# A change to a kernel

A Trainium2 kernel in raw Bass. Each change is traced through the code before it is run; then its result is given, and at the end why.

## The inputs

The reference program's inputs, by name, type and shape:

~~~text
x: float32 [64, 128, 256]
adj: float32 [64, 128, 128]
L0_gnn_Wq: float32 [256, 256]
L0_gnn_bq: float32 [256]
L0_gnn_Wk: float32 [256, 256]
L0_gnn_bk: float32 [256]
L0_gnn_Wv: float32 [256, 256]
L0_gnn_bv: float32 [256]
L0_gnn_Wo: float32 [256, 256]
L0_gnn_bo: float32 [256]
L0_gnn_g1: float32 [256]
L0_gnn_b1: float32 [256]
L0_gnn_g2: float32 [256]
L0_gnn_b2: float32 [256]
L0_gnn_Wf1: float32 [256, 1024]
L0_gnn_bf1: float32 [1024]
L0_gnn_Wf2: float32 [1024, 256]
L0_gnn_bf2: float32 [256]
L1_gnn_W1: float32 [256, 256]
L1_gnn_a_src1: float32 [8, 32]
L1_gnn_a_dst1: float32 [8, 32]
L1_gnn_g1: float32 [256]
L1_gnn_b1: float32 [256]
L1_gnn_W2: float32 [256, 256]
L1_gnn_a_src2: float32 [1, 256]
L1_gnn_a_dst2: float32 [1, 256]
L1_gnn_g2: float32 [256]
L1_gnn_b2: float32 [256]
~~~

## The kernel

This version passes the check below. Parts that the changes do not touch are left out, as marked.

~~~python
from contextlib import ExitStack
import concourse.bass as bass
from concourse import mybir
F32 = mybir.dt.float32
F32R = mybir.dt.float32r
ALU = mybir.AluOpType
ACT = mybir.ActivationFunctionType
AX = mybir.AxisListType.X
P = 128
D = 256
KT = D // P
G = 4
W4 = G * P
H = 8
HD = D // H
HA = HD + 1
FF = 4 * D
FT = FF // P
LOGIT_SCALE = HD ** -0.5
LOG_3_4 = -0.2876820724517809
EXP_LIMIT = 66.0
AVW = 96
ROWS = 40
TROW = 96
def wait_for(eng, sem, value):
    if isinstance(value, int) and value <= 0:
        return
    eng.wait_ge(sem, value)
def build(nc, x, adj, wq, bq, wk, bk, wv, bv, wo, bo, g1, b1, g2, b2, wf1, bf1, wf2, bf2,
          w1, as1, ad1, lg1, lb1, w2, as2, ad2, lg2, lb2, out):
    NG = x.shape[0]
    NC = NG // G
    assert x.shape[1:] == (P, D) and NC >= 4 and NC % 2 == 0
    ctx = ExitStack()
    with ctx:
        def sb(name, shape, dt=F32):
            return ctx.enter_context(nc.sbuf_tensor(name, shape, dt))
        def sem(name):
            return ctx.enter_context(nc.semaphore(name))
        def psum(name):
            return ctx.enter_context(nc.psum_tensor(name, [P, 512], F32))
        base_of_x = (nc.sbuf_base + 31) // 32 * 32
        x_all = sb("x_all", [P, NG * D])
        adj_in = [sb(f"adj_in{r}", [P, G, P]) for r in range(2)]
        ident = sb("ident", [P, P])
        neg_half = sb("neg_half", [P, G])
        zero_g = sb("zero_g", [P, G])
        eps_l0 = sb("eps_l0", [P, G])
        eps_l1 = sb("eps_l1", [P, G])
        whl = {}
        for name, kt, n in (("wq", KT, D), ("wk", KT, D), ("wv", KT, D), ("wf1", KT, FF),
                            ("wf2", FT, D), ("w1", KT, D), ("w2", KT, D), ("wst1", KT, P), ("wst2", KT, P)):
            whl[name] = [sb(f"{name}_{part}", [P, kt, n], F32R) for part in ("hi", "lo")]
        wo_sb = sb("wo_sb", [P, KT, D])
        bo_bc, bf2_bc, c1_bc, c2_bc = (sb(n, [P, D]) for n in ("bo_bc", "bf2_bc", "c1_bc", "c2_bc"))
        warm = sb("warm", [P, G])
        cols = sb("cols", [P, 40])
        bcol = sb("bcol", [P, 14])
        sel = sb("sel", [P, H, P], F32R)
# ... lines 60 to 65 stand in the diff
        mv = sb("mv", [P, G, 2])
        ve = sb("ve", [P, G])
        rstd = sb("rstd", [P, G])
        neg_mr = sb("neg_mr", [P, G])
        xn = sb("xn", [P, G, D])
        xh = sb("xh", [P, KT, W4], F32R)
        xl = sb("xl", [P, KT, W4], F32R)
        REGION = 58 * 1024
        base_of_region = (nc.sbuf_base + 31) // 32 * 32
        sb("region", [P, REGION // 4 + 8])
        def overlay(base, limit):
            at = [base]
            def alloc(name, shape, dt=F32):
                t = nc.alloc_sbuf_tensor_at(name, shape, dt, offset=at[0])
                n = 4
                for d in shape[1:]:
                    n *= d
                at[0] += (n + 31) // 32 * 32
                assert at[0] <= limit, name
# ... lines 85 to 95 left out
        wag = o("wag", [P, 2, 2, KT, H])
        wst = o("wst", [P, 2, KT, P])
        wc = o("wc", [P, 2, KT, ROWS])
        grp = o("grp", [ROWS, 16])
# ... lines 100 to 103 left out
        v_sb = [o(f"v{r}", [P, G * H * HA]) for r in range(2)]
# ... lines 105 to 119 left out
        hb = [o(f"hb{r}", [P, G * H * HA + AVW - HA]) for r in range(2)]
        bq_sb = [o(f"bqs{r}", [P, G, 24]) for r in range(2)]
        rp = [o(f"rp{r}", [P, W4], F32R) for r in range(2)]
        tmx = o("tmx", [24, G])
        tms = o("tms", [ROWS, G])
        u_sb = o("u_sb", [ROWS, W4])
        rb = o("rb", [P, W4])
        pp = [o(f"pp{r}", [P, G, P]) for r in range(2)]
        o_sb = o("o_sb", [P, G, H * HA])
# ... lines 129 to 131 left out
        F = [psum("F0"), psum("F1")]
        BK = ctx.enter_context(nc.psum_tensor("BK", [P, 6, 512], F32))
        LE = BK[:, 0:4, :].rearrange("p r (q n) -> p r q n", n=P)
        O_ps = BK[:, 4, 0:H * HA].rearrange("p (h c) -> p h c", c=HA)
        D_O = (3, 4, 5, 3)
        def head_out(bank, h):
            return BK[:, bank, h * HA:h * HA + AVW]
        def head_in(t, g, h):
            return t[:, (g * H + h) * HA:(g * H + h) * HA + AVW]
        AT_ps = BK[:, 4, 0:D]
        WO_ps = BK[:, 5, 0:D]
        w_in = [sem("w_in_qkvo"), sem("w_in_ff"), sem("w_in_l1"), sem("w_in_cols"), sem("w_in_rows")]
        s_ident = sem("s_ident")
        setup_dve = sem("setup_dve")
        setup_pe = sem("setup_pe")
        setup_act = sem("setup_act")
        setup_pool = sem("setup_pool")
        s_clear = sem("s_clear")
        x_in = [sem("x_in0"), sem("x_in1")]
        adj_ld = [sem("adj_ld0"), sem("adj_ld1")]
        ln_st, ln_mv, ln_ve, ln_rs, ln_xn, ln_t, ln_xh, ln_xl = (
            sem(n) for n in ("ln_st", "ln_mv", "ln_ve", "ln_rs", "ln_xn", "ln_t", "ln_xh", "ln_xl"))
        ln_mr = sem("ln_mr")
        ln_nm = sem("ln_nm")
        adj_t = sem("adj_t")
        sp_gates = sem("sp_gates")
        a_et, a_ft, a_qk, a_qkev, a_v, a_vev = (sem(n) for n in ("a_et", "a_ft", "a_qk", "a_qkev", "a_v", "a_vev"))
        a_l, a_nm, a_e, a_tt, a_pt, a_o, a_rs, a_ri, a_att, a_at, a_ac, a_wo, a_x = (
            sem(n) for n in ("a_l", "a_nm", "a_e", "a_tt", "a_pt", "a_o", "a_rs", "a_ri", "a_att", "a_at", "a_ac",
                             "a_wo", "a_x"))
        a_xb = sem("a_xb")
        b_xb = sem("b_xb")
        c_xb, d_xb = sem("c_xb"), sem("d_xb")
# ... lines 165 to 171 stand in the diff
        C_START, Y_START = 1, 16
        CA, CB, CC, CD = 0, NC, 2 * NC, 3 * NC
        EPS = {CA: eps_l0, CB: eps_l0, CC: eps_l1, CD: eps_l1}
        def nm_count(c, first):
            return c if first == CA else c - (CC - NC)
        def xs(i, g):
            return x_all[:, bass.ds((i * G + g) * D, D)]
        def chunks(eng, step, n=NC):
            for i in range(2):
                step(i, 0, i)
            with eng.Fori(1, n // 2 - 1) as t:
                step(t * 2, t, 0)
# ... lines 184 to 189 stand in the diff
        setup_at = {}
        block = ctx.enter_context(nc.Block())
        small_cols = [(b1, 0), (bq, 2), (bk, 4), (bv, 6), (g1, 8), (g2, 10), (b2, 12), (bf1, 14),
                      (lb1, 22), (lg1, 24), (lb2, 26), (lg2, 28)]
        @block.vector
        def _(dve):
            def stats(c, i, g):
                dve.bn_stats(st[:, g, :], xs(i, g)).then_inc(ln_st, 1)
            def aggr(c):
                for g in range(G):
                    dve.bn_aggr(mv[:, g, :], st[:, g, :]).then_inc(ln_mv, 1)
            def normalise(c, i, graphs=range(G)):
                dve.wait_ge(ln_rs, c + 1)
                wait_for(dve, ln_t, c * KT)
                for g in graphs:
                    dve.tensor_scalar(xn[:, g, :], xs(i, g), mv[:, g, 0:1], rstd[:, g:g + 1],
                                      ALU.subtract, ALU.mult).then_inc(ln_xn, 1)
            def ln_lo(c):
                for kt in range(KT):
                    dve.wait_ge(ln_xh, c * KT + kt + 1)
                    dve.tensor_tensor(xl[:, kt, :], F[kt][:], xh[:, kt, :].bitcast(F32), ALU.subtract).then_inc(ln_xl, 1)
            steps = [0]
            def done(ins):
                steps[0] += 1
                ins.then_inc(setup_dve, 1)
            def settle():
                dve.wait_ge(setup_dve, steps[0])
            def split(name, gain_at):
                hi, lo, w = whl[name][0], whl[name][1], stage[name]
                kts = w.shape[1]
                for kt in range(kts):
                    if gain_at is None:
                        done(dve.tensor_copy(hi[:, kt, :], w[:, kt, :]))
                    else:
                        done(dve.tensor_scalar(hi[:, kt, :], w[:, kt, :], cols[:, gain_at + kt:gain_at + kt + 1], None, ALU.mult))
                settle()
                for kt in range(kts):
                    if gain_at is None:
                        done(dve.tensor_tensor(lo[:, kt, :], w[:, kt, :], hi[:, kt, :].bitcast(F32), ALU.subtract))
                    else:
                        done(dve.scalar_tensor_tensor(out=lo[:, kt, :], in0=w[:, kt, :], scalar=cols[:, gain_at + kt:gain_at + kt + 1],
                                                      in1=hi[:, kt, :].bitcast(F32), op0=ALU.mult, op1=ALU.subtract))
            for n in range(2):
                done(dve.memset(wst[:, n], 0.0))
                done(dve.memset(wc[:, n], 0.0))
                done(dve.memset(wa[:, n], 0.0))
            done(dve.memset(exp_bias[:], LOG_3_4 - 1.0))
# ... lines 237 to 249 left out
            done(dve.tensor_tensor(bcol[:, 0:4], BK[:, 4, 0:4], cols[:, 2:6], ALU.add))
            done(dve.tensor_tensor(bv_col[:], BK[:, 4, 4:6], cols[:, 6:8], ALU.add))
            settle()
            done(dve.tensor_scalar(bcol[:, 0:2], bcol[:, 0:2], LOGIT_SCALE, None, ALU.mult))
            setup_at["projections"] = steps[0]
            def setup_rows():
                for n, b in enumerate((bv_col[:], cols[:, 22:24], cols[:, 26:28])):
                    done(dve.tensor_copy(b_wide[n][:], b.unsqueeze(2).to_broadcast([P, KT, P])))
                dve.wait_ge(s_ident, 6)
                done(dve.tensor_reduce(grp[:], ident[0:ROWS, :].rearrange("p (a b) -> p a b", b=8), AX, ALU.add))
                done(dve.tensor_tensor(sel[:], ident[:, 0:H].unsqueeze(2).to_broadcast([P, H, P]),
                                       ident[:, 32:32 + H].unsqueeze(2).to_broadcast([P, H, P]), ALU.add))
                done(dve.tensor_copy(sel_d[:], ident[:, 0:1].to_broadcast([P, P])))
                settle()
                done(dve.tensor_tensor(grp[:, 8:9], grp[:, 0:1], grp[:, 4:5], ALU.add))
                done(dve.tensor_tensor(grp[:, 9:10], grp[:, 1:2], grp[:, 2:3], ALU.add))
                settle()
                done(dve.tensor_tensor(sgn[:], grp[:, 8:9], grp[:, 9:10], ALU.subtract))
# ... lines 268 to 273 stand in the diff
                    w = stage[name]
                    for side in range(2):
                        settle()
                        done(dve.tensor_tensor(prod[:], w[:], a_bc[2 * layer + side][:].unsqueeze(1).to_broadcast([P, KT, D]), ALU.mult))
                        settle()
                        done(dve.tensor_reduce(wa[:, layer, side, :, 0:heads], prod[:].rearrange("p k (h d) -> p k h d", h=heads), AX, ALU.add))
                    settle()
                    for side in range(2):
# ... lines 282 to 289 stand in the diff
                    hi, lo = whl[f"wst{layer + 1}"]
                    done(dve.tensor_copy(hi[:], wst[:, layer]))
                    settle()
                    done(dve.tensor_tensor(lo[:], wst[:, layer], hi[:].bitcast(F32), ALU.subtract))
                setup_at["rows"] = steps[0]
            def setup_biases():
                dve.wait_ge(setup_pe, 2)
# ... lines 297 to 303 stand in the diff
            def a_ft_out(i, par):
                dve.wait_ge(a_et, i + 1)
                f = ft_sb[par][:].rearrange("p g n -> p (g n)")
                dve.scalar_tensor_tensor(out=f, in0=F[0][:], scalar=1.0 / 3.0, in1=f, op0=ALU.add, op1=ALU.mult).then_inc(a_ft, 1)
            def a_max(sp, half):
                if half == 0:
                    dve.wait_ge(a_l, sp + 1)
                dve.tensor_reduce(nmx[:, half * H:(half + 1) * H].rearrange("p (r q) -> p r q", r=2), LE[:, 2 * half:2 * half + 2],
                                  AX, ALU.max, negate=True).then_inc(a_nm, 1)
            def a_pt_out(sp, par, pp, r):
                dve.wait_ge(a_tt, sp * 4 + (r + 1))
                f = ft_sb[par][:, 2 * pp:2 * pp + 2, :].unsqueeze(2).to_broadcast([P, 2, KT, P])
                dve.tensor_tensor(pt_sb[pp][:, 4 * r:4 * r + 4, :].rearrange("p (g t) n -> p g t n", t=KT),
                                  LE[:, r].rearrange("p (g t) n -> p g t n", t=KT), f, ALU.mult).then_inc(a_pt, 1)
            def a_norm(s):
                dve.wait_ge(a_o, s + 1)
                dve.tensor_scalar(rsum[:], O_ps[:, :, HD], 1e-6, None, ALU.max).then_inc(a_rs, 1)
# ... lines 321 to 324 left out
                dve.tensor_tensor(att[:].rearrange("p (h d) -> p h d", d=HD), O_ps[:, :, 0:HD],
                                  rinv[:].unsqueeze(2).to_broadcast([P, H, HD]), ALU.mult).then_inc(a_att, 1)
            def a_resid(i, g, s):
                dve.wait_ge(a_wo, s + 1)
                dve.wait_ge(a_xb, i * G + g + 1)
                dve.tensor_tensor(xs(i, g), WO_ps, xs(i, g), ALU.add).then_inc(a_x, 1)
# ... lines 331 to 334 left out
                        dve.wait_ge(a_x, G)
                    elif par == 0:
                        dve.wait_ge(x_in[1], (half + 1) * 16)
                    else:
                        dve.wait_ge(x_in[0], (half + 2) * 16)
                for n in graphs:
                    stats(i + CA + 1, 0 if final else i + 1, n)
            def a_step(i, half, par):
                first, tail = (isinstance(i, int) and i == n for n in (0, NC))
                for pp in range(2):
                    s, sp = i * G + (2 * pp - G), i * 2 + (pp - 2)
                    back = not (isinstance(s, int) and s < 2)
                    old = not (isinstance(s, int) and s < 3)
                    if not first:
                        a_max(sp, 0)
                    if pp == 0:
# ... lines 351 to 367 stand in the diff
                        a_norm(s - 1)
                    if not first:
                        a_pt_out(sp, 1 - par, pp, 2)
                        a_pt_out(sp, 1 - par, pp, 3)
                    if pp == 0 and not tail:
                        a_stats(i, half, par, (2, 3))
                        dve.wait_ge(ln_st, (i + CA + 2) * G)
                    if back:
                        a_resid(*((i - 2, 2) if pp == 0 else (i - 1, 0)), s - 2)
                    if pp == 0 and not tail:
                        aggr(i + CA + 1)
                if first:
                    setup_biases()
            chunks(dve, a_step)
            a_step(NC, NC // 2, 0)
            a_norm(NG - 2)
            a_resid(NC - 1, 1, NG - 3)
            a_norm(NG - 1)
            a_resid(NC - 1, 2, NG - 2)
            a_resid(NC - 1, 3, NG - 1)
            def b_step(i, half, par):
# ... lines 389 to 394 left out
                    dve.tensor_tensor(gl[:, f, :], gf[f % 2][:], gh[:, f, :].bitcast(F32), ALU.subtract).then_inc(b_gl, 1)
                    if f == 0:
                        dve.wait_ge(*((b_x, G) if final else (a_x, (i + 2) * G)))
                    if f < 2:
                        stats(i + CB + 1, nxt, 2 * f)
                        stats(i + CB + 1, nxt, 2 * f + 1)
                    if f == 2:
                        aggr(i + CB + 1)
                    if f == 4:
                        normalise(i + CB + 1, nxt)
                ln_lo(i + CB + 1)
                for g in range(G):
                    dve.wait_ge(b_o, i * G + g + 1)
                    dve.wait_ge(b_xb, i * G + g + 1)
                    dve.tensor_tensor(xs(i, g), BK[:, 4 + g % 2, 0:D], xs(i, g), ALU.add).then_inc(b_x, 1)
            chunks(dve, b_step)
# ... lines 411 to 443 stand in the diff
                    dve.wait_ge(*((c_x, C_START + G) if final else (b_x, (i + 2) * G)))
                for g in graphs:
                    stats(i + CC + 1, 0 if final else i + 1, g)
            def rows_max_and_aggr(i, first):
                more = not (isinstance(i, int) and i == NC - 1 and first == CD)
                if more:
                    dve.wait_ge(ln_st, (i + first + 2) * G)
                rows_max(i + (first - CC))
                if more:
                    aggr(i + first + 1)
            def c1_front(i, par, h):
                if h == 1:
                    if not (isinstance(i, int) and i == 0):
                        ln_lo(i + CC)
                    next_stats(i, (0, 1))
                if h == 2:
                    next_stats(i, (2, 3))
                if h == 3:
                    rows_max_and_aggr(i, CC)
# ... lines 463 to 469 stand in the diff
            def c_scale(i, par, h):
                dve.wait_ge(c_bc, i * H + h + 1)
                dve.wait_ge(c_gt, i + 1)
                wait_for(dve, c_o, i * H + (h - 1))
                for g in range(G):
                    r = dve.scalar_tensor_tensor(out=pp[h % 2][:, g, :], in0=BK[:, h % 2, g * P:(g + 1) * P],
                                                 scalar=bq_sb[par][:, g, 16 + h:17 + h], in1=gt_sb[par][:, g, :],
                                                 op0=ALU.max, op1=ALU.mult)
                r.then_inc(c_pp, 1)
            def c_recip(i):
                dve.wait_ge(c_ev, i * G + G)
                wait_for(dve, c_att, i * G + C_START)
                dve.reciprocal(crec[:], o_sb[:].rearrange("p g (h c) -> p g h c", c=HA)[:, :, :, HD]).then_inc(c_rec, 1)
            def c1_step(i, half, par):
                back = not (isinstance(i, int) and i == 0)
                for h in range(H):
                    if back:
                        c_scale(i - 1, 1 - par, h)
                    c1_front(i, par, h)
                    if h == 1 and back and not (isinstance(i, int) and i == 1):
                        c_recip(i - 2)
            dve.wait_ge(b_x, NG)
            dve.memset(tms[:], 0.0).then_inc(c_zero, 1)
            dve.memset(rb[:], 0.0).then_inc(c_zero, 1)
            for r in range(2):
                dve.memset(hb[r][:, G * H * HA:], 0.0).then_inc(c_zero, 1)
                dve.memset(rp[r][:].bitcast(F32), 0.0).then_inc(c_zero, 1)
            dve.wait_ge(c_zero, 6)
            chunks(dve, c1_step)
            for h in range(H):
                c_scale(NC - 1, (NC - 1) % 2, h)
                if h == 0:
# ... lines 502 to 507 stand in the diff
                for g in range(G):
                    dve.scalar_tensor_tensor(out=pp[0][:, g, :], in0=BK[:, 0, g * P:(g + 1) * P],
                                             scalar=bq_sb[par][:, g, 16:17], in1=gt_sb[par][:, g, :],
                                             op0=ALU.max, op1=ALU.mult).then_inc(d_pp, 1)
            def d_recip(i, g):
                dve.wait_ge(d_o, i * G + g + 1)
                dve.reciprocal(crec[:, g, 0:1], BK[:, D_O[g], D:D + 1]).then_inc(d_rec, 1)
            def d_norm(i, half, par, g):
                if g == 0:
                    dve.wait_ge(y_out[par], half * 16 + Y_START)
                dve.wait_ge(d_rec, i * G + g + 1)
                dve.wait_ge(d_xb, i * G + g + 1)
                dve.scalar_tensor_tensor(out=y_sb[par][:, g, :], in0=BK[:, D_O[g], 0:D], scalar=crec[:, g, 0:1],
                                         in1=xs(i, g), op0=ALU.mult, op1=ALU.add).then_inc(d_y, 1)
            def c2_step(i, half, par):
# ... lines 523 to 526 left out
                    d_scale(i - 1, 1 - par)
                if more:
                    for g in range(2 if back else 0, G):
                        if not back and g == 0:
                            dve.wait_ge(c_x, C_START + NG)
                        stats(i + CD + 1, i + 1, g)
                rows_max_and_aggr(i, CD)
                rows_exponent(i + NC, 1)
                for g in range(3):
                    if back:
                        d_recip(i - 1, g)
                prev = (i - 1, half - (1 - par), 1 - par)
                if more:
                    normalise(i + CD + 1, i + 1, (3,))
                if back:
                    d_norm(*prev, 0)
# ... lines 543 to 549 stand in the diff
                    d_recip(i - 1, 3)
                    d_norm(*prev, 3)
                if early:
                    stats(i + CD + 2, i + 2, 1)
            chunks(dve, c2_step)
            d_scale(NC - 1, 1)
            for g in range(G):
                d_recip(NC - 1, g)
                d_norm(NC - 1, NC // 2 - 1, 1, g)
        @block.sync
        def _(sp):
            def gate(sem, value):
                if isinstance(value, int) and value <= 0:
                    return
                sp.wait_ge(sem, value)
                sp.sem_inc(sp_gates, 1)
# ... lines 566 to 617 left out
        def _(pool):
# ... lines 619 to 630 left out
            def add_bias(i, first, bias, signal):
                for g in range(G):
                    pool.wait_ge(ln_xn, (i + first) * G + G)
                    pool.tensor_tensor(xs(i, g), xs(i, g), bias[:], ALU.add).then_inc(signal, 1)
            def setup_gains():
                pool.wait_ge(w_in[2], 32)
                pool.wait_ge(w_in[1], 32)
                for name, gain_at in FF_L1:
                    if gain_at is not None:
                        w = stage[name]
                        pool.tensor_tensor(scaled[name][:], w[:],
                                           cols[:, gain_at:gain_at + KT].unsqueeze(2).to_broadcast([P, KT, w.shape[2]]),
                                           ALU.mult).then_inc(setup_pool, 1)
# ... lines 644 to 650 left out
            def rstd_of(c, eps):
                pool.wait_ge(ln_mv, c * G + G)
                pool.tensor_tensor(ve[:], mv[:, :, 1], eps[:], ALU.add).then_inc(ln_ve, 1)
                pool.wait_ge(ln_ve, c + 1)
                pool.tensor_tensor(rstd[:], ve[:], neg_half[:], ALU.pow).then_inc(ln_rs, 1)
            def neg_mean_of(c, first):
                pool.wait_ge(ln_rs, c + 1)
                pool.tensor_tensor(ve[:], mv[:, :, 0], rstd[:], ALU.mult).then_inc(ln_mr, 1)
# ... lines 659 to 664 left out
            for first, last in ((CA, NC - 1), (CB, NC - 1), (CC, NC - 1), (CD, NC - 1)):
# ... lines 666 to 688 left out
                def rows_lo(e, par):
                    pool.wait_ge(c_rp, e + 1)
                    pool.tensor_tensor(rp[par][32:40, :], rb[32:40, :], rp[par][32:40, :].bitcast(F32), ALU.subtract).then_inc(c_lo, 1)
                    pool.wait_ge(c_lo, e + 1)
                def residual(i):
                    for g in range(G):
                        pool.wait_ge(c_rec, i + 1)
                        wait_for(pool, c_x, i * G + C_START)
                        pool.tensor_tensor(atc[:, g, :].rearrange("p (h d) -> p h d", d=HD),
                                           o_sb[:, g, :].rearrange("p (h c) -> p h c", c=HA)[:, :, 0:HD],
                                           crec[:, g, :].unsqueeze(2).to_broadcast([P, H, HD]), ALU.mult).then_inc(c_att, 1)
                    for g in range(G):
                        pool.wait_ge(c_xb, i * G + g + 1)
                        pool.wait_ge(c_att, i * G + g + 1 + C_START)
                        pool.tensor_tensor(xs(i, g), atc[:, g, :], xs(i, g), ALU.add).then_inc(c_x, 1)
# ... lines 704 to 708 left out
        def _(act):
            for vec, at in small_cols:
                n = vec.shape[0] // P
                with nc.allow_non_contiguous_dma("a vector as columns"):
                    act.dma_start(cols[:, at:at + n], vec.rearrange("(k p) -> p k", p=P)).then_inc(w_in[3], 16)
# ... lines 714 to 717 left out
            def setup_hi():
                act.wait_ge(setup_pool, 3)
                act.wait_ge(w_in[1], 32)
                for name, gain_at in FF_L1:
                    act.activation(whl[name][0][:], (stage if gain_at is None else scaled)[name][:], ACT.Copy).then_inc(setup_act, 1)
            def ln_hi(c):
                for kt in range(KT):
                    act.wait_ge(ln_t, c * KT + kt + 1)
                    act.activation(xh[:, kt, :], F[kt][:], ACT.Copy).then_inc(ln_xh, 1)
            def a_adj(i, par):
                act.wait_ge(adj_t, i + 1)
                act.activation(ft_sb[par][:].rearrange("p g n -> p (g n)"), F[0][:], ACT.Exp,
                               bias=exp_bias[:, 0:1], scale=2.0).then_inc(a_et, 1)
            def a_qk_out(i, par, n):
                dst = (q_sb, k_sb)[n // 2][par][:, n % 2, :]
                act.wait_ge(a_qk, i * 4 + n + 1)
                act.activation(dst, F[(n + 1) % 2][:], ACT.Identity, bias=bcol[:, n:n + 1],
                               scale=LOGIT_SCALE if n < 2 else 1.0).then_inc(a_qkev, 1)
            def a_v_out(i, par, n):
                act.wait_ge(a_v, i * 2 + n + 1)
                for e in range(2):
                    r = act.activation(v_sb[par][:, (2 * n + e) * H * HA:(2 * n + e + 1) * H * HA].rearrange("p (h c) -> p h c", c=HA)[:, :, 0:HD],
                                       F[1 - n][:, e * D:(e + 1) * D].rearrange("p (h c) -> p h c", c=HD), ACT.Copy)
                r.then_inc(a_vev, 1)
            def a_exps(sp, r):
                if r % 2 == 0:
                    act.wait_ge(a_nm, sp * 2 + (r // 2 + 1))
                for q in range(4):
                    j = 4 * r + q
                    e = act.activation(e_sb[:, j, :], LE[:, r, q, :], ACT.Exp, bias=nmx[:, j:j + 1], scale=1.0)
                e.then_inc(a_e, 1)
            def a_att_copy(s):
                act.wait_ge(a_at, s + 1)
                wait_for(act, a_wo, s)
                act.activation(att_t[:], AT_ps, ACT.Copy).then_inc(a_ac, 1)
            def normalise(i, first, graphs):
# ... lines 754 to 762 left out
                for g in graphs:
                    act.activation(xn[:, g, :], xs(nxt, g), ACT.Identity, scale=rstd[:, g:g + 1],
                                   bias=neg_mr[:, g:g + 1]).then_inc(ln_xn, 1)
# ... lines 766 to 814 left out
            def b_step(i, half, par):
                for f in range(FT):
                    act.wait_ge(b_h, i * FT + f + 1)
                    if f == 0:
                        wait_for(act, b_o, i * G)
                    wait_for(act, b_gl, i * FT + (f - 1))
                    act.activation(gf[f % 2][:], BK[:, f % 4, :], ACT.Gelu, bias=bcol[:, 6 + f:7 + f])
                    act.activation(gh[:, f, :], BK[:, f % 4, :], ACT.Gelu, bias=bcol[:, 6 + f:7 + f]).then_inc(b_gh, 1)
                ln_hi(i + CB + 1)
            act.activation(warm[:], zero_g[:], ACT.Gelu)
            act.wait_ge(a_x, NG)
            chunks(act, b_step)
            act.activation(warm[:], zero_g[:], ACT.Exp)
            def c_front(i, par, first):
                c = i + first
                if not (isinstance(c, int) and c == CC):
                    ln_hi(c)
                if first == CD and not (isinstance(i, int) and i == 0):
                    d_hb(i - 1, 1 - par, 1)
# ... lines 834 to 852 stand in the diff
                act.wait_ge(c_h, e * 2 + 1 + n)
                for g in range(2 * n, 2 * n + 2):
                    r = act.activation(hb[par][:, g * (D + 1):g * (D + 1) + D],
                                       BK[:, 1 + n, (g % 2) * D:(g % 2 + 1) * D],
                                       ACT.Copy, scale=bq_sb[par][:, g, 8:9])
                r.then_inc(c_hb, 1)
            act.wait_ge(c_zero, 6)
            def c_out_copy(i):
                wait_for(act, c_att, i * G + C_START)
                for g in range(G):
                    act.wait_ge(c_o, (i + 1) * H)
                    act.activation(o_sb[:, g, :], BK[:, 2 + g, 0:H * HA], ACT.Copy).then_inc(c_ev, 1)
            def c1_step(i, half, par):
                if not (isinstance(i, int) and i < 2):
                    c_out_copy(i - 2)
                c_front(i, par, CC)
# ... lines 869 to 877 left out
        def _(pe):
# ... lines 879 to 882 left out
            def wide(dst, name, at):
                hi, lo = whl[name]
                for kt in range(KT):
                    r = three(dst, hi[:, kt, at:at + P], lo[:, kt, at:at + P], xh[:, kt, :], xl[:, kt, :], kt == 0, kt == KT - 1)
# ... lines 887 to 895 left out
            def ln_turn(c):
                pe.wait_ge(ln_xn, c * G + G)
                for kt in range(KT):
                    for g in range(G):
                        r = pe.transpose(F[kt][:, g * P:(g + 1) * P], xn[:, g, kt * P:(kt + 1) * P], ident[:])
                    r.then_inc(ln_t, 1)
            def bias_column(w, m, width, b_at, rows, col):
                for kt in range(KT):
                    r = pe.matmul(BK[0:rows, 4, col:col + 1], w[:, kt, m:m + width], cols[:, b_at + kt:b_at + kt + 1],
# ... lines 905 to 912 left out
            def setup_biases():
# ... lines 914 to 918 left out
                for layer, b_at in ((0, 22), (1, 26)):
                    bias_column(wc[:, layer], 0, ROWS, b_at, ROWS, 14 + layer)
                for n, (dst, name) in enumerate(((BK[:, 3, 0:D], "wo"), (BK[:, 5, 0:D], "w1"), (BK[:, 5, D:2 * D], "w2"))):
# ... lines 922 to 926 left out
            def a_proj(i, n):
                wait_for(pe, *(((ln_xl, (i + CA) * KT + 2)), (a_ft, i + 1), (a_qkev, i * 4 + 1), (a_qkev, i * 4 + 2))[n])
                wide(F[(n + 1) % 2][:], ("wq", "wk")[n // 2], (n % 2) * P).then_inc(a_qk, 1)
            def a_vproj(i, g):
                n, e = g // 2, g % 2
                pe.wait_ge(a_qkev, i * 4 + 3 + n)
                r = tall(F[1 - n][:, e * D:(e + 1) * D], "wv", g, e == 0)
                if e == 1:
                    r.then_inc(a_v, 1)
            def adj_turn(c, half, par, first):
# ... lines 937 to 939 left out
                for g in range(G):
                    r = pe.transpose(F[0][:, g * P:(g + 1) * P], adj_in[par][:, g, :], ident[:])
                r.then_inc(adj_t, 1)
            def a_logits(sp, i, par, pp):
                pe.wait_ge(a_qkev, i * 4 + 4)
                wait_for(pe, a_pt, sp * 4)
                for g in range(2):
                    n = slice((2 * pp + g) * P, (2 * pp + g + 1) * P)
                    for t in range(KT):
                        for r in range(4):
                            rows = slice(r * HD, (r + 1) * HD)
                            m = pe.matmul(LE[:, r, 2 * g + t, :], q_sb[par][rows, t, n], k_sb[par][rows, t, n],
                                          start=True, stop=True, tile_position=(r * HD, 0))
# ... lines 953 to 958 left out
            def a_av(s, sp, i, par, pp, g):
# ... lines 960 to 962 left out
                for h in range(H):
                    j, at = 4 * (h % 4) + 2 * g + h // 4, ((2 * pp + g) * H + h) * HA
                    for c in range(4):
                        rows = slice(c * HD, (c + 1) * HD)
                        m = pe.matmul(O_ps[rows, h, :], pt_sb[pp][:, j, rows], v_sb[par][:, at:at + HA],
                                      start=True, stop=True, tile_position=(0, c * HD))
# ... lines 969 to 980 left out
            def a_step(i, half, par):
                first, tail = (isinstance(i, int) and i == n for n in (0, NC))
                for pp in range(2):
                    s, sp = i * G + (2 * pp - G), i * 2 + (pp - 2)
                    back = not (isinstance(s, int) and s < 2)
                    old = not (isinstance(s, int) and s < 3)
# ... lines 987 to 996 left out
                    if old:
# ... lines 998 to 1046 left out
            def b_step(i, half, par):
                pe.wait_ge(ln_xl, (i + CB) * KT + 2)
                for f in range(FT):
                    wait_for(pe, b_gh, i * FT + (f - 3))
                    wide(BK[:, f % 4, :], "wf1", f * P).then_inc(b_h, 1)
                ln_turn(i + CB + 1)
                hi, lo = whl["wf2"]
                for g in range(G):
                    dst = BK[:, 4 + g % 2, 0:D]
                    n = slice(g * P, (g + 1) * P)
                    wait_for(pe, b_x, i * G + (g - 1))
                    for f in range(FT):
                        pe.wait_ge(b_gl, i * FT + f + 1)
                        pe.matmul(dst, gh[:, f, n], hi[:, f, :], start=(f == 0), stop=False)
                        pe.matmul(dst, gl[:, f, n], hi[:, f, :], start=False, stop=False)
                        r = pe.matmul(dst, gh[:, f, n], lo[:, f, :], start=False, stop=(f == FT - 1))
                    r.then_inc(b_o, 1)
            pe.wait_ge(a_x, NG)
            pe.wait_ge(setup_act, setup_act_steps)
            pe.wait_ge(setup_pool, setup_pool_steps)
            chunks(pe, b_step)
            def c_turn(i, first):
                c, e = i + first, i + (first - CC)
                if isinstance(c, int) and c == CC:
                    return
# ... lines 1072 to 1078 stand in the diff
                hi, lo = whl[("wst1", "wst2")[(first - CC) // NC]]
                r = three(F[1][:], hi[:, kt, :], lo[:, kt, :], xh[:, kt, :], xl[:, kt, :], kt == 0, kt == KT - 1)
                if kt == KT - 1:
                    r.then_inc(c_st_done, 1)
            def c_b_turn(i, first):
                pe.wait_ge(c_rb, i + (first - CC) + 1)
                for g in range(G):
                    r = pe.transpose(F[1][:, g * P:(g + 1) * P], rb[:, g * P:(g + 1) * P], ident[:])
                r.then_inc(c_bqt, 1)
            def c1_front(i, half, par, h):
                if h == 0:
                    c_turn(i, CC)
                if h == 1:
                    adj_turn(i + CC, half, par, CC)
                    c_st(i, CC, 0)
                if h == 2:
                    c_st(i, CC, 1)
                if h == 3:
                    pe.wait_ge(c_gt, i + 1)
# ... lines 1098 to 1104 stand in the diff
                        r.then_inc(c_h, 1)
            def c_bcast(i, par, h):
                pe.wait_ge(c_rp, i + 1)
                pe.wait_ge(c_lo, i + 1)
                wait_for(pe, c_pp, i * H + (h - 1))
                pe.matmul(BK[:, h % 2, :], sel[:, h, :], rp[par][:], start=True, stop=True).then_inc(c_bc, 1)
            def c_av(i, par, h):
                pe.wait_ge(c_pp, i * H + h + 1)
                if h == 0:
                    pe.wait_ge(c_hb, i * 2 + 2)
                    pe.wait_ge(c_one, i + 1)
                for g in range(G):
                    if h == 0:
                        wait_for(pe, c_ev, i * G + (g - G + 1))
                    for c in range(4):
                        rows = slice(c * HD, (c + 1) * HD)
                        r = pe.matmul(BK[rows, 2 + g, h * HA:(h + 1) * HA], pp[h % 2][:, g, rows],
                                      hb[par][:, (g * H + h) * HA:(g * H + h + 1) * HA],
                                      start=True, stop=True, tile_position=(0, c * HD))
# ... lines 1124 to 1141 left out
            def d_bcast(i):
                pe.wait_ge(c_rb, i + NC + 1)
                wait_for(pe, d_pp, i * G)
                pe.matmul(BK[:, 0, :], sel_d[:], rb[:], start=True, stop=True).then_inc(d_bc, 1)
            def d_av(i, par, g):
                if g == 0:
                    pe.wait_ge(c_hb, (i + NC) * 2 + 2)
                    pe.wait_ge(c_one, i + NC + 1)
# ... lines 1150 to 1154 left out
                pe.matmul(BK[:, D_O[g], 0:D + 1], pp[0][:, g, :], hb[par][:, g * (D + 1):(g + 1) * (D + 1)],
                          start=True, stop=True).then_inc(d_o, 1)
            def d_h(i, g):
                r = tall(BK[:, 1 + g // 2, (g % 2) * D:(g % 2 + 1) * D], "w2", g, g % 2 == 0)
                if g % 2 == 1:
                    r.then_inc(c_h, 1)
            def c2_step(i, half, par):
# ... lines 1162 to 1171 left out
                wait_for(pe, c_hb, (i + NC) * 2)
# ... lines 1173 to 1202 left out
~~~

## The check

Each version is built for the chip and then run in the instruction-level simulator with its race detector on. The run must end, and the outputs must be finite and agree with the reference within bounds. A version can fail by a data race, a semaphore race, a deadlock, NaN or inf, wrong values, a read of memory that it has not written, or a refusal by the build. The simulator fills memory that was never written with NaN and refuses most reads of bytes that still belong to an earlier tile.

## Change 1, to the kernel above

~~~diff
--- before.py
+++ after.py
@@ -60,6 +60,7 @@
         sel_d = sb("sel_d", [P, P])
         sgn = sb("sgn", [ROWS, 1])
         scl = sb("scl", [ROWS, 1])
+        msc = sb("msc", [ROWS, 1])
         cb = [sb(f"cb{n}", [ROWS, 1]) for n in range(2)]
         exp_bias = sb("exp_bias", [P, 1])
         st = sb("st", [P, G, 6])
@@ -165,7 +166,7 @@
         b_h, b_gh, b_gl, b_o, b_x = (sem(n) for n in ("b_h", "b_gh", "b_gl", "b_o", "b_x"))
         c_gt, c_st_done, c_rows, c_rb, c_bqt, c_bq, c_h, c_hb, c_one, c_zero = (
             sem(n) for n in ("c_gt", "c_st_done", "c_rows", "c_rb", "c_bqt", "c_bq", "c_h", "c_hb", "c_one", "c_zero"))
-        c_rp, c_lo = sem("c_rp"), sem("c_lo")
+        c_rp, c_lo, c_tms = sem("c_rp"), sem("c_lo"), sem("c_tms")
         c_bc, c_pp, c_o, c_ev, c_rec, c_att, c_x = (sem(n) for n in ("c_bc", "c_pp", "c_o", "c_ev", "c_rec", "c_att", "c_x"))
         d_bc, d_pp, d_o, d_rec, d_y = (sem(n) for n in ("d_bc", "d_pp", "d_o", "d_rec", "d_y"))
         y_out = [sem("y_out0"), sem("y_out1")]
@@ -184,6 +185,10 @@
                 step(t * 2 + 1, t, 1)
             for i in range(n - 2, n):
                 step(i, n // 2 - 1, i % 2)
+        def hb_view(par, layer):
+            if layer == 0:
+                return hb[par][:, 0:G * H * HA].rearrange("p (g h c) -> p g h c", g=G, h=H)
+            return hb[par][:, 0:G * (D + 1)].rearrange("p (g h c) -> p g h c", g=G, h=1)
         FF_L1 = (("wf1", 10), ("wf2", None), ("w1", 24), ("w2", 28))
         setup_act_steps = len(FF_L1)
         setup_pool_steps = 2 * len(FF_L1) - 1
@@ -268,6 +273,8 @@
                 done(dve.tensor_tensor(grp[:, 10:11], grp[:, 8:9], grp[:, 2:3], ALU.subtract))
                 settle()
                 done(dve.scalar_tensor_tensor(out=scl[:], in0=grp[:, 10:11], scalar=0.8, in1=grp[:, 1:2], op0=ALU.mult, op1=ALU.add))
+                settle()
+                done(dve.tensor_tensor(msc[:], sgn[:], scl[:], ALU.mult))
                 dve.wait_ge(w_in[2], 32)
                 dve.wait_ge(w_in[4], 16 * 6)
                 for layer, (name, heads, gain_at) in enumerate((("w1", H, 24), ("w2", 1, 28))):
@@ -282,8 +289,9 @@
                         done(dve.tensor_tensor(wag[:, layer, side], wa[:, layer, side],
                                                cols[:, gain_at:gain_at + KT].unsqueeze(2).to_broadcast([P, KT, H]), ALU.mult))
                     settle()
-                    for at, side in ((0, 0), (8, 1), (16, 1), (32, 0), (TROW, 1), (TROW + 8, 1), (TROW + 16, 1)):
-                        done(dve.tensor_copy(wst[:, layer, :, at:at + H], wag[:, layer, side]))
+                    for at, side, factor in ((0, 0, 0.8), (8, 1, 1.0), (16, 1, -0.8), (32, 0, 0.8),
+                                             (TROW, 1, 1.0), (TROW + 8, 1, 1.0), (TROW + 16, 1, 1.0)):
+                        done(dve.tensor_scalar(wst[:, layer, :, at:at + H], wag[:, layer, side], factor, None, ALU.mult))
                     for at in (0, 32):
                         done(dve.tensor_tensor(wc[:, layer, :, at:at + H], wa[:, layer, 0], wa[:, layer, 1], ALU.add))
                     settle()
@@ -297,7 +305,7 @@
                 done(dve.tensor_tensor(bo_bc[:], BK[:, 3, 0:D], bo_bc[:], ALU.add))
                 done(dve.tensor_tensor(bcol[:, 6:14], BK[:, 4, 6:14], cols[:, 14:22], ALU.add))
                 for n in range(2):
-                    done(dve.tensor_copy(cb[n][:], BK[0:ROWS, 4, 14 + n:15 + n]))
+                    done(dve.tensor_tensor(cb[n][:], BK[0:ROWS, 4, 14 + n:15 + n], scl[:], ALU.mult))
                 done(dve.tensor_copy(c1_bc[:], BK[:, 5, 0:D]))
                 done(dve.tensor_copy(c2_bc[:], BK[:, 5, D:2 * D]))
                 setup_at["all"] = steps[0]
@@ -351,17 +359,18 @@
                         ln_lo(i + CA)
                     if not first:
                         a_max(sp, 1)
-                        a_pt_out(sp, 1 - par, pp, 0)
                     if back:
                         a_norm(s - 2)
+                    if old:
+                        a_resid(*((i - 2, 1) if pp == 0 else (i - 2, 3)), s - 3)
+                    if not first:
+                        a_pt_out(sp, 1 - par, pp, 0)
                     if pp == 0 and not tail:
                         a_ft_out(i, par)
                         if first:
                             setup_rows()
                     if not first:
                         a_pt_out(sp, 1 - par, pp, 1)
-                    if old:
-                        a_resid(*((i - 2, 1) if pp == 0 else (i - 2, 3)), s - 3)
                     if pp == 0 and not tail:
                         a_stats(i, half, par, (0, 1))
                     if back:
@@ -411,33 +420,18 @@
             def rows_max(e):
                 dve.wait_ge(c_st_done, e + 1)
                 dve.tensor_reduce(tmx[:], F[1][TROW:TROW + 24, :].rearrange("p (g n) -> p g n", n=P), AX, ALU.max).then_inc(c_rows, 1)
-                dve.wait_ge(c_rows, e * 5 + 1)
-                dve.tensor_scalar(tms[0:24, :], tmx[:], sgn[0:24, 0:1], None, ALU.mult).then_inc(c_rows, 1)
-                dve.tensor_copy(tms[32:40, :], tmx[0:8, :]).then_inc(c_rows, 1)
             def rows_exponent(e, layer):
-                dve.wait_ge(c_rows, e * 5 + 3)
-                dve.scalar_tensor_tensor(out=u_sb[:].rearrange("p (g n) -> p g n", n=P),
-                                         in0=F[1][0:ROWS, :].rearrange("p (g n) -> p g n", n=P), scalar=cb[layer][:, 0:1],
-                                         in1=tms[:].unsqueeze(2).to_broadcast([ROWS, G, P]), op0=ALU.add, op1=ALU.add).then_inc(c_rows, 1)
-                dve.wait_ge(c_rows, e * 5 + 4)
-                dve.tensor_scalar(u_sb[:], u_sb[:], scl[:, 0:1], EXP_LIMIT, ALU.mult, ALU.min).then_inc(c_rows, 1)
-            def hb_view(par, layer):
-                if layer == 0:
-                    return hb[par][:, 0:G * H * HA].rearrange("p (g h c) -> p g h c", g=G, h=H)
-                return hb[par][:, 0:G * (D + 1)].rearrange("p (g h c) -> p g h c", g=G, h=1)
-            def bq_out(e, par, layer):
-                heads = (H, 1)[layer]
-                dve.wait_ge(c_bqt, e + 1)
-                dve.tensor_copy(bq_sb[par][:], F[1][:].rearrange("p (g c) -> p g c", c=P)[:, :, 0:24]).then_inc(c_bq, 1)
-                dve.wait_ge(c_bq, e + 1)
-                dve.tensor_copy(hb_view(par, layer)[:, :, :, D // heads], bq_sb[par][:, :, 8:8 + heads]).then_inc(c_one, 1)
+                dve.wait_ge(c_tms, e + 1)
+                for g in range(G):
+                    r = dve.tensor_scalar(u_sb[:, g * P:(g + 1) * P], F[1][0:ROWS, g * P:(g + 1) * P], tms[:, g:g + 1], EXP_LIMIT,
+                                          ALU.add, ALU.min)
+                r.then_inc(c_rows, 1)
             def hb_out(e, par, n):
                 dve.wait_ge(c_h, e * 2 + n + 1)
-                for g in range(2 * n, 2 * n + 2):
-                    r = dve.tensor_tensor(hb_view(par, 0)[:, g, :, 0:HD],
-                                          F[n][:, (g % 2) * D:(g % 2 + 1) * D].rearrange("p (h d) -> p h d", h=H),
-                                          bq_sb[par][:, g, 8:8 + H].unsqueeze(2).to_broadcast([P, H, HD]), ALU.mult)
-                r.then_inc(c_hb, 1)
+                dve.tensor_tensor(hb_view(par, 0)[:, 2 * n:2 * n + 2, :, 0:HD],
+                                  F[n][:].rearrange("p (g h d) -> p g h d", g=2, h=H),
+                                  bq_sb[par][:, 2 * n:2 * n + 2, 8:8 + H].unsqueeze(3).to_broadcast([P, 2, H, HD]),
+                                  ALU.mult).then_inc(c_hb, 1)
             def next_stats(i, graphs):
                 final = isinstance(i, int) and i == NC - 1
                 if graphs[0] == 0:
@@ -463,7 +457,7 @@
                 if h == 4:
                     rows_exponent(i, 0)
                 if h == 6:
-                    bq_out(i, par, 0)
+                    dve.wait_ge(c_bq, i + 1)
                     hb_out(i, par, 0)
                 if h == 7:
                     hb_out(i, par, 1)
@@ -502,6 +496,7 @@
                     c_recip(NC - 2)
             c_recip(NC - 1)
             def d_scale(i, par):
+                dve.wait_ge(c_bq, i + NC + 1)
                 dve.wait_ge(d_bc, i + 1)
                 dve.wait_ge(c_gt, i + NC + 1)
                 wait_for(dve, d_o, i * G)
@@ -543,7 +538,6 @@
                 early = not (isinstance(i, int) and i >= NC - 2)
                 if early:
                     stats(i + CD + 2, i + 2, 0)
-                bq_out(i + NC, par, 1)
                 if back:
                     d_norm(*prev, 1)
                     d_norm(*prev, 2)
@@ -834,19 +828,34 @@
                 act.wait_ge(adj_t, c - NC + 1)
                 act.activation(gt_sb[par][:].rearrange("p g n -> p (g n)"), F[0][:], ACT.Exp).then_inc(c_gt, 1)
                 if first == CC:
-                    act.wait_ge(c_rows, i * 5 + 5)
+                    rows_shift(i, 0)
+                    act.wait_ge(c_rows, i * 2 + 2)
                     wait_for(act, c_lo, i)
                     act.activation(rb[0:ROWS, :], u_sb[:], ACT.Exp).then_inc(c_rb, 1)
                     act.activation(rp[par][0:ROWS, :], u_sb[:], ACT.Exp).then_inc(c_rp, 1)
+                    bq_out(i, par, 0)
                     normalise(i, CC, range(G))
                 else:
-                    act.wait_ge(c_rows, (i + NC) * 5 + 5)
+                    rows_shift(i + NC, 1)
+                    act.wait_ge(c_rows, (i + NC) * 2 + 2)
                     if isinstance(i, int) and i == 0:
                         act.wait_ge(c_lo, NC)
                     else:
                         act.wait_ge(d_bc, i)
                     act.activation(rb[0:ROWS, :], u_sb[:], ACT.Exp).then_inc(c_rb, 1)
                     normalise(i, CD, (0, 1, 2))
+                    bq_out(i + NC, par, 1)
+            def rows_shift(e, layer):
+                act.wait_ge(c_rows, e * 2 + 1)
+                act.activation(tms[0:24, :], tmx[:], ACT.Identity, bias=cb[layer][0:24, 0:1], scale=msc[0:24, 0:1])
+                act.activation(tms[32:40, :], tmx[0:8, :], ACT.Identity, bias=cb[layer][0:8, 0:1],
+                               scale=msc[0:8, 0:1]).then_inc(c_tms, 1)
+            def bq_out(e, par, layer):
+                heads = (H, 1)[layer]
+                act.wait_ge(c_bqt, e + 1)
+                row = F[1][:].rearrange("p (g c) -> p g c", c=P)
+                act.activation(bq_sb[par][:], row[:, :, 0:24], ACT.Copy).then_inc(c_bq, 1)
+                act.activation(hb_view(par, layer)[:, :, :, D // heads], row[:, :, 8:8 + heads], ACT.Copy).then_inc(c_one, 1)
             def d_hb(i, par, n):
                 e = i + NC
                 act.wait_ge(c_bq, e + 1)
@@ -1072,7 +1081,7 @@
                 if first == CC or isinstance(i, int) and i == 0:
                     wait_for(pe, c_hb, e * 2)
                 else:
-                    pe.wait_ge(c_bq, e)
+                    pe.wait_ge(c_one, e)
                 ln_turn(c)
             def c_st(i, first, kt):
                 pe.wait_ge(ln_xl, (i + first) * KT + 2)
@@ -1098,7 +1107,7 @@
                 if h == 5:
                     c_b_turn(i, CC)
                 if h == 6:
-                    pe.wait_ge(c_bq, i + 1)
+                    pe.wait_ge(c_one, i + 1)
                 for g in {3: (0,), 4: (1,), 6: (2, 3)}.get(h, ()):
                     r = tall(F[g // 2][:, (g % 2) * D:(g % 2 + 1) * D], "w1", g, g % 2 == 0)
                     if g % 2 == 1:
~~~

### Trace

1. The hunks in order.
- `msc` [ROWS,1] is added to SBUF; semaphore `c_tms` is added; `hb_view` moves to the outer scope.
- Setup computes `msc = sgn*scl`; `wst` copies become scalings by 0.8, 1.0, -0.8, 0.8 (1.0 from `TROW`); `cb` is multiplied by `scl`.
- `a_step`: `a_norm(s - 2)` and `a_resid(.., s - 3)` move ahead of `a_pt_out(.., 0)`.
- `rows_max` keeps one instruction; `rows_exponent` becomes four `tensor_scalar`s; `c_rows` goes from 5 to 2 per trip.
- `bq_out` moves from VectorE to ScalarE; `hb_out` is one 4-D operation; `d_scale` gains a `c_bq` wait.
- ScalarE gains `rows_shift` and `bq_out`; two PE waits go from `c_bq` to `c_one`.

2. Is the algebra the same? `grp` gives `sgn` = +1 on rows 0-7 and 32-39, -1 on 8-23. `grp[:,10]` is `grp8 - g2`, so `scl` is 0.8, 1.0, -0.8, 0.8 on the row groups at 0, 8, 16, 32. The old result was `(F1 + cb + tms)*scl`. The new weights carry exactly those factors, `cb` carries `scl`, and `msc` is 0.8, -1, 0.8. For rows 32-39 the code uses `msc[0:8]` and `cb[0:8]`: both groups have factor 0.8, and `wc` is filled alike `for at in (0, 32)`. The max rows from 96 keep factor 1.0. Rows 24-31 of `tms` hold the memset zero. Values agree.

3. Are `scl` and `msc` ready? `settle()` follows `scl` before `msc`; further settles follow in the layer loop. `setup_biases()` runs at the end of the first `a_step`, after `setup_rows()`. `setup_at` is taken from `steps[0]`, so the added increment is counted. ScalarE reads `cb` and `msc` only after `c_zero` and `c_rows`, later on VectorE's queue. Space grows by a few bytes.

4. `c_rows`, e=0: `rows_max` brings 1; ScalarE waits `e*2 + 1` = 1, writes `tms`, raises `c_tms` to 1; VectorE waits 1, writes `u_sb`, `c_rows` 2; ScalarE waits 2. For e=5: 11, `c_tms` 6, 12. For e=2NC-1: 4NC-1, 2NC, 4NC. Only the second `tms` activation signals; ScalarE is strict FIFO by the Trainium skill's PSUM page, and `a_exps` likewise signals only its last write. The next `rows_max` overwrites `tmx` after VectorE met `c_tms`. The next `tms` write follows ScalarE's wait on `2e+2`. `u_sb` for e+1 is written after `c_tms` e+2, which ScalarE raises behind its `exp` reads.

5. Legality: `rows_shift` has bias and scale from partition 0, as has its input `tmx`; the output at 32 starts on a quadrant. Scalar pointer plus immediate was the form of the removed operation. In `hb_out` each operand has three free dimensions, (2,8,32), strides 264,33,1 for the output and a 32-wide broadcast for `bq_sb`; `a_pt_out` uses a broadcast of the same rank. Layer 1's ones target is [P,4,1] and its source `row[:, :, 8:9]` is [P,4,1].

6. Does F[1] get overwritten while ScalarE reads it? Both reads precede `c_one`. PE waits `c_one, i + 1` before `tall` for g=2,3, and `c_one, e` in `c_turn`. At the first CD trip `c_hb` is waited instead, and its n=1 part needed the tall matmul already behind `c_one`. VectorE's n=0 `hb_out` reads F[0], another bank. That answers the collision question.

7. Who still uses `bq_sb[par]` and `hb[par]` when ScalarE writes? At i=2, `c_scale(0)` ran in step 1, before VectorE's `c_rows` 5, which ScalarE waited for. `c_out_copy(0)` waited `c_o` 8, after all `c_av(0)`. In CD, `c_bqt` comes from PE after its earlier matmuls, which complete in program order. VectorE fills columns 0:32 and ScalarE column 32 of each 33: concurrent but disjoint bytes. `c_av` waits for both `c_hb` and `c_one`.

8. Readers after the move: `c_scale(i)` runs in step i+1, after the h==6 wait on `c_bq`. `d_scale(i-1)` waits `c_bq, i + NC + 1` in its own index. `d_hb` waits `c_bq, e + 1`, raised earlier on its own queue.

9. Can ScalarE's earlier `bq_out` deadlock CC? It waits `c_bqt` from PE at h==5, which needs `c_rb` (already raised) and the previous trip's `c_pp`. VectorE's h==5 work is `c_scale(i-1)`, needing nothing from ScalarE's later `normalise`. VectorE blocks on `c_bq` only at h==6.

10. CD adds a wait: VectorE's `rows_exponent` now needs ScalarE past `d_hb(i-1, .., 1)` and `adj_t`. If PE issued `adj_turn` behind `d_av(i-1, 3)`, whose bank 3 needs `d_norm` after `rows_exponent`, a cycle would form. PE's `c2_step` is mostly left out. In `c1_front` `adj_turn` stands before `c_st`, and `d_h(i-1)` uses `xh` before it is replaced. No cycle is visible.

11. Phase A: `a_resid(s-3)` needs `a_wo` s-2; its `a_norm(s-3)` ran in the previous pair. `a_norm(s-2)` needs `O` from the previous pair's `pt`. Neither input needs this pair's `a_pt_out(0)`. PE's issue order between `a_tt` and `a_wo` is left out; no printed line places `a_wo` behind this pair's `a_pt`. The order of `a_x` increments is unchanged.

12. The riskiest new access is ScalarE's F[1] read, closed by `pe.wait_ge(c_one, i + 1)`. What is left is a possible deadlock through the unseen PE order in steps 10 and 11. Nothing printed yields a fault, so a pass is forecast.

Verdict before the run: it passes the check (chance of passing: 80 in 100).

### Result

The version passed the check. It also gave the right result on a Trainium2 chip.

## Why change 1 passed

A near version failed with a data race:

~~~text
RaceCondition: Single-core race (core 0)
READ(bqs1_98) without proper synchronization with prior op WRITE(bqs1_98) which is Activation instruction #1633, but this READ is only synchronized with Activation instructions through #1632.
Prior Instruction I-5363 : ACT Activation wait:S[c_bqt]>=32 out=[dt.float32@bqs1_98_set:[[96, 128], [1, 96]]] in=[dt.float32@F1_set:[[512, 128], [128, 4], [1, 24]], 0, 1, 0] func=ActivationFunctionType.Copy  update:S[c_bq]++1
[cut]
~~~

From that version to this one:

~~~diff
--- before.py
+++ after.py
@@ -497,4 +497,5 @@
             c_recip(NC - 1)
             def d_scale(i, par):
+                dve.wait_ge(c_bq, i + NC + 1)
                 dve.wait_ge(d_bc, i + 1)
                 dve.wait_ge(c_gt, i + NC + 1)
~~~

The change moves the write of `bq_sb` from VectorE to ScalarE. Before it, VectorE's own `bq_out` wrote `bq_sb` and then ran `dve.wait_ge(c_bq, e + 1)`, which protected the later read in `d_scale` too. With the writer on another engine that wait is gone, and the code's rule decides: a cross-engine read needs a wait that covers the write.

`d_scale` reads `bq_sb[par][:, g, 16:17]`. In the closing call, `d_scale(NC - 1, 1)`, its other waits do not cover this. `d_bc` comes from PE after `c_rb`, which ScalarE raises before `bq_out`; `c_gt` is raised earlier still.

The near version lacks only `dve.wait_ge(c_bq, i + NC + 1)`. Its message names the Copy into `bqs1` that updates `c_bq`, Activation #1633, with the read synchronized only through #1632. The writer waits `c_bqt` for 32, so by the code e = 31. The reader is not named; it is likely the closing `d_scale(NC - 1, 1)` with NC = 16, and #1632 is likely the `exp` that raises `c_rb`, provided that `normalise`, which stands between the two and is partly left out, issues nothing on the last trip. In earlier trips a left-out wait may have covered the read.

In phase C the same kind of read, in `c_scale`, lies behind `dve.wait_ge(c_bq, i + 1)` at `h == 6`.

The trace in hindsight. The forecast was right. Step 8 decided it: it found that `d_scale` waits on `c_bq` in its own index, the very line the near version lacks. Step 12 gave the riskiest place to the F[1] read instead; the near run shows `bq_sb` breaking when its wait is missing, while F[1] without its wait was not run.



Steps 10 and 11 rested partly on left-out PE lines. The pass settles that no cycle arose in the simulated run, and the separate chip run also ended with the right result.

To carry over. When a producer moves to another engine and takes its wait with it, list every reader of the buffer, the closing calls after the loop included, and check that each lies behind a wait that covers the write: on a semaphore raised by the write itself or by a later compute instruction or drain of its engine, directly or through another engine's waits, not only on one raised before it.
